# A change to a kernel

A Trainium2 kernel in raw Bass. Each change is traced through the code before it is run; then its result is given, and at the end why.

## The inputs

From the reference program:

~~~python
kernel_name = 'mk_decoder_postln_d1_seqx_r8_d7e14a'
~~~

The reference program's inputs, by name, type and shape:

~~~text
x: float32 [2, 512, 128]
ctx_1024: float32 [2, 154, 128]
L0_attn_wq: float32 [128, 128]
L0_attn_wk: float32 [128, 128]
L0_attn_wv: float32 [128, 128]
L0_attn_in_proj_w: float32 [384, 128]
L0_attn_in_proj_b: float32 [384]
L0_attn_out_w: float32 [128, 128]
L0_attn_out_b: float32 [128]
L0_xattn_Wq: float32 [128, 128]
L0_xattn_bq: float32 [128]
L0_xattn_Wk: float32 [128, 128]
L0_xattn_bk: float32 [128]
L0_xattn_Wv: float32 [128, 128]
L0_xattn_bv: float32 [128]
L0_xattn_Wo: float32 [128, 128]
L0_xattn_bo: float32 [128]
L0_ffn_wg: float32 [8, 128]
L0_ffn_w1: float32 [8, 256, 128]
L0_ffn_w3: float32 [8, 256, 128]
L0_ffn_w2: float32 [8, 128, 256]
~~~

## The kernel

This version passes the check below. Parts that the changes do not touch are left out, as marked.

~~~python
import numpy as np
import concourse.bass as bass
from concourse import mybir
from contextlib import ExitStack
FP32 = mybir.dt.float32
BF16 = mybir.dt.bfloat16
FP32R = mybir.dt.float32r
U32 = mybir.dt.uint32
ALU = mybir.AluOpType
ACT = mybir.ActivationFunctionType
AX = mybir.AxisListType
B, S, D = 2, 512, 128
SC = 154
H, HD = 16, 8
G = 4
NG = H // G
QT = S // 128
E, I = 8, 256
FT = E * I // 128
WC = 4
PARTS = 3
ROWS = PARTS * PARTS * HD
KR = 96
SCP = 160
TAIL = SC - 128
NEG = -1e30
SCALE = float(np.float32(HD) ** np.float32(-0.5))
EPS = 1e-5
NU = 2 * B * NG
W_A = {n: i for i, n in enumerate(["wq", "wk", "wv", "iq", "iqs", "ik", "iks", "iv", "ivs", "out"])}
W_X = {n: i for i, n in enumerate(["q", "qs", "k", "ks", "v", "o"])}
C_CA, C_SA, C_CQ, C_SQ = 0, S, 2 * S, 3 * S
C_CK, C_SK = 4 * S, 4 * S + SC
C_ID = 4 * S + 2 * SC
C_IOTA = C_ID + 128
C_POW = C_IOTA + E
NC32 = C_POW + QT
H_ID, H_MA, H_MB, H_SEL = 0, 128, 256, 384
NC16 = H_SEL + E * 128
def unit(u):
    return u // (B * NG), u // NG % B, u % NG
def a_banks(u):
    if unit(u)[0] == 0:
        out = []
        for i in range(QT):
            n = min(G, QT // (i + 1)) if i < 2 else 1
            for j in range(0, G, n):
                out.append(([(i, j + k) for k in range(n)], 128 * (i + 1)))
        return out
    blocks = [(i, j) for i in range(QT) for j in range(G)]
    return [(blocks[k:k + 3], SC) for k in range(0, QT * G, 3)]
def b_banks(u):
    if unit(u)[0] == 0:
        out = [[(0, j, 0)] for j in range(G)]
        out += [[(1, j, 0), (3, j, S - 128)] for j in range(G)]
        out += [[(2, j, 0), (2, j + 1, 256)] for j in range(0, G, 2)]
        return out
    return [[(0, j, 0)] for j in range(G)] + [[(1, None, 0)]]
def masks(u, kt):
    return 2 * QT * u + {0: 2, 1: 4, 3: 6, 2: 8}[kt]
def a_base(u):
    return sum(len(a_banks(v)) for v in range(u))
def b_base(u):
    return sum(len(b_banks(v)) for v in range(u))
P = dict(second=3.0, pace=4.0, ctx=40.0, gap=8.0, stack=6.0, mt=1.5, b=8.0, bc=6.0, pv=1.0,
         w1=65.0, w3=115.0, w2=60.0, wlead=9.0, wstep=6.0, ln=2.5, cq=1.2)
def make_plan():
    items = []
    n = [0]
    def at(t, kind, *args):
        items.append((t, n[0], kind, args))
        n[0] += 1
    for b in range(B):
        t = -20.0 if b == 0 else P["second"]
        d = 1.0 if b == 0 else P["pace"]
        at(t, "U", b, "q")
        at(t + d, "U", b, "k")
        at(t + 2 * d, "H", b, "q")
        at(t + 3 * d, "H", b, "k")
        at(t + 3 * d + 0.1, "SPLIT", b, "q"); at(t + 3 * d + 0.2, "SPLIT", b, "k")
        at(t + 3 * d + 0.3, "STACK", 0, b)
        at(t + 4 * d, "U", b, "v")
        at(t + 5 * d, "VH", b)
    at(-13.7, "TAIL")
    at(P["ctx"], "CK")
    at(P["ctx"] + 0.1, "STACKCK")
    at(P["ctx"] + 1, "CV")
    start, bt_end, stacked = 0.0, 0.0, {}
    for u in range(NU):
        st, b, g = unit(u)
        na = len(a_banks(u))
        nb = len(b_banks(u))
        if st == 1 and g == 0:
            start = max(start + (P["gap"] if b == 0 else 0), stacked[b] + P["stack"])
        width = max(na, nb)
        for k in range(na):
            at(start + k, "A", u, k)
        at(start + na + P["mt"], "MT", u)
        bt = max(start + na + (P["b"] if st == 0 else P["bc"]), bt_end)
        bt_end = bt + width
        step = width / nb
        for k in range(nb):
            at(bt + (k + 1) * step - 0.7, "B", u, k)
        if st == 0:
            at(bt + 4 * step, "MK", u, 0)
            at(bt + 8 * step, "MK", u, 1)
            at(bt + 8.1 * step, "MK", u, 3)
            at(bt + 10 * step, "MK", u, 2)
            at(bt + 5 * step + P["pv"], "PV", u, 0)
            at(bt + 9 * step + P["pv"], "PV", u, 1)
            at(bt + 9.1 * step + P["pv"], "PV", u, 3)
            at(bt + 10.5 * step + P["pv"], "PV", u, 2)
        else:
            at(bt + 4.5 * step + P["pv"], "PV", u, 0)
            at(bt + 5.5 * step + P["pv"], "PV", u, 1)
        at(bt + width + P["pv"] + 1.5, "POC", u)
        at(bt + width + P["pv"] + 3, "OT", u)
        if g == NG - 1:
            t = bt + width + P["pv"] + 4.5
            at(t, "ONT", st, b)
            at(t + 0.7, "OP", st, b)
            at(t + 0.9, "LN", st, b)
            at(t + P["ln"], "LNX", st, b)
            at(t + 3.5, "XT", st, b)
            if st == 0:
                at(t + 4.5, "CQ", b)
                at(t + 4.5 + P["cq"], "CQ2", b)
                at(t + 4.5 + 2 * P["cq"], "CQ3", b)
                at(t + 4.5 + 2 * P["cq"], "STACK", 1, b)
                stacked[b] = t + 4.5 + 2 * P["cq"]
            else:
                at(t + 4.5, "LG", b)
                at(t + 5.2, "GATE", b)
                at(t + 7.5, "WT", b)
        if u == NU - 1:
            end = bt + width + P["pv"] + 2
        start += width
    at(P["w2"], "W2")
    for c in range(2 * WC):
        t = (P["w1"] if c < WC else P["w3"]) + P["wstep"] * (c % WC)
        at(t - P["wlead"], "WD", c)
        at(t, "WS", c)
    for b in range(B):
        for e in range(E):
            at(end + FT * b + 2 * e - 1.6, "BC", b, e)
        for f in range(FT):
            at(end + FT * b + f, "F1", b, f)
            at(end + FT * b + f + 2.6, "F2", b, f)
        t = end + FT * (b + 1) + 2
        at(t, "YE", b)
        at(t + 0.1, "YT", b)
        at(t + 0.2, "LN", 2, b)
        at(t + 0.25, "LNX", 2, b)
        at(t + 0.3, "OUT", b)
    items.sort(key=lambda x: (x[0], x[1]))
    return [(kind, args) for _, _, kind, args in items]
PLAN = make_plan()
JOBS = {"U": 1, "H": 1, "VH": 1, "CK": 2, "CV": 1, "MT": 1, "OT": 1, "ONT": 1, "OP": 1, "XT": 1,
        "CQ": 2, "LG": 1, "WT": 1, "BC": 1, "YT": 1}
def job_numbers():
    numbers, n = {}, 0
    for item in PLAN:
        if item[0] in JOBS:
            numbers[item] = n
            n += JOBS[item[0]]
    return numbers
JOB = job_numbers()
def layer_kernel(nc, xt_d, x_d, ctxt_d, wa_d, wx_d, wg_d, bcol_d, brow_d, c32_d, c16_d, tail_d, w1_d, w3_d, w2_d, out_d):
    scr_q = nc.dram_tensor("scr_q", [2 * B, NG, PARTS, 32, S], BF16, kind="Internal").ap()
    scr_k = nc.dram_tensor("scr_k", [B, NG, PARTS, 32, S], BF16, kind="Internal").ap()
    scr_c = nc.dram_tensor("scr_c", [B, NG, PARTS, 32, SCP], BF16, kind="Internal").ap()
    ctx = ExitStack()
    with ctx:
        def sb(name, shape, dt=FP32):
            return ctx.enter_context(nc.sbuf_tensor(name, shape, dt))
        def sem(name):
            return ctx.enter_context(nc.semaphore(name))
# ... lines 178 to 186 left out
        c16 = sb("c16", [128, NC16], BF16)
        qst = sb("qst", [KR, B, H, S], BF16)
        kst = []
        wparts = []
        for b in range(B):
            early = nc.sbuf_tensor(f"kst{b}", [KR, H, S], BF16)
            kst.append(early.__enter__())
            early.__exit__(None, None, None)
            wparts.append([sb(f"w{2 * b + 1}{p}", [128, FT * 128], FP32R) for p in ("high", "low")])
        kstc = sb("kstc", [KR, B, H, SCP], BF16)
        early = nc.sbuf_tensor("ab", [128, 2, 2, S], FP32)
        ab = early.__enter__()
        early.__exit__(None, None, None)
        x_high = sb("x_high", [128, B, S], FP32R)
        x_low = sb("x_low", [128, B, S], FP32R)
        part = sb("part", [128, 2, PARTS, S], BF16)
        rest = sb("rest", [128, 2, S])
        partc = sb("partc", [128, PARTS, B, SCP], BF16)
        early = nc.sbuf_tensor("v0", [128, QT, H, 32], FP32)
        v_sb = [early.__enter__()]
        early.__exit__(None, None, None)
        w2 = sb("w2", [128, FT * 128])
        v_sb.append(sb("v1", [128, QT, H, 32]))
        vc_sb = sb("vc_sb", [128, B, H, 32])
        vblk = sb("vblk", [128, B, NG, G, 32])
        negm = sb("negm", [128, 2, QT, G])
        mres = sb("mres", [128, 2, QT, G])
        mpart = sb("mpart", [128, 2, QT, PARTS, G], BF16)
        mrow = sb("mrow", [PARTS * G, 2, S], BF16)
        prob = sb("prob", [128, 2, 5 * S])
        early = nc.sbuf_tensor("prob_more", [128, 2, 5 * S], FP32)
# ... lines 218 to 236 left out
        gpart = sb("gpart", [128, QT, PARTS, E], BF16)
        gT = part[0:PARTS * E, 0, 0:B, :]
        yT = ot_sb[:, :]
        ident = c32[:, C_ID:C_ID + 128]
        iden16 = c16[:, H_ID:H_ID + 128]
        psA = [ctx.enter_context(nc.psum_tensor(f"psA{i}", [128, 512], FP32)) for i in range(2)]
        psB = [ctx.enter_context(nc.psum_tensor(f"psB{i}", [128, 512], FP32)) for i in range(2)]
        psO = [ctx.enter_context(nc.psum_tensor(f"psO{i}", [128, 512], FP32)) for i in range(2)]
        psJ = [ctx.enter_context(nc.psum_tensor(f"psJ{i}", [128, 512], FP32)) for i in range(2)]
# ... lines 246 to 249 left out
        s_x1 = sem("s_x1")
        s_tail = [sem(f"s_tail{i}") for i in range(B + 1)]
        s_zero = sem("s_zero")
        s_xb = sem("s_xb")
        j_full = sem("j_full")
        j_done = [sem("j_done0"), sem("j_done1")]
        s_p1 = sem("s_p1")
        s_p2 = sem("s_p2")
        s_p3 = sem("s_p3")
        s_cp1 = sem("s_cp1")
        s_cp2 = sem("s_cp2")
        s_cres = sem("s_cres")
        s_cp3 = sem("s_cp3")
        s_sw = [sem(f"s_sw{i}") for i in range(7)]
        s_st = [[sem(f"s_st{a}_{g}") for g in range(NG)] for a in range(2 * B)]
        s_ck = sem("s_ck")
        s_a = sem("s_a")
        s_ar = sem("s_ar")
        s_mp = sem("s_mp")
        s_mr = [sem("s_mr0"), sem("s_mr1")]
        s_b = sem("s_b")
        s_e = sem("s_e")
        s_mk = sem("s_mk")
        s_pv = sem("s_pv")
# ... lines 274 to 279 left out
        s_gw = sem("s_gw")
        s_wd = [sem("s_wd0"), sem("s_wd1")]
        s_w2 = sem("s_w2")
        s_wh = sem("s_wh")
        s_wl = sem("s_wl")
        s_xh = sem("s_xh")
        s_sg = sem("s_sg")
        s_h1 = sem("s_h1")
        s_h3 = sem("s_h3")
        s_si = sem("s_si")
        s_gg = sem("s_gg")
        s_y = sem("s_y")
        s_yT = sem("s_yT")
        s_out = sem("s_out")
        s_dve = sem("s_dve")
        s_pool = sem("s_pool")
        block = ctx.enter_context(nc.Block())
        def job_done(eng, *item):
            n = JOB[(item[0], item[1:])] + JOBS[item[0]] - 1
            eng.wait_ge(j_done[n % 2], n // 2 + 1)
        def wait_stacks(eng, st, b, g):
            eng.wait_ge(s_st[2 * st + b][g], 16 * (6 if st == 0 else 3))
            if st == 0:
                eng.wait_ge(s_tail[b], 16 * 4)
            else:
                eng.wait_ge(s_ck, 16 * B * PARTS)
                eng.wait_ge(s_tail[B], 16 * 2 * B)
        def prob_at(u, kt, j):
            if unit(u)[0] == 0:
                half = (prob, prob_more)[j // 2]
                base = j % 2 * 1280 + [0, 512, 1024, 896][kt]
                return half[:, u % 2, base:base + S - 128 * kt]
            n = j if kt == 0 else G
            return prob[:, u % 2, n * S:(n + 1) * S]
        @block.sync
        def _(sp):
            def tails(b):
                for h in range(0, H, 8):
                    sp.dma_start(qst[ROWS:KR, b, h:h + 8, :],
                                 bass.AP(tail_d.tensor, 0, [[2 * S, KR - ROWS], [0, 8], [1, S]])).then_inc(s_tail[b], 16)
                    sp.dma_start(kst[b][ROWS:KR, h:h + 8, :],
                                 bass.AP(tail_d.tensor, S, [[2 * S, KR - ROWS], [0, 8], [1, S]])).then_inc(s_tail[b], 16)
            sp.dma_start(xT[:, 0, :], xt_d[:, 0, :]).then_inc(s_in[0], 16)
            sp.dma_start(wa[:, 0:3, :], wa_d[:, 0:3, :]).then_inc(s_in[0], 16)
            sp.dma_start(wa[:, 3:7, :], wa_d[:, 3:7, :]).then_inc(s_iq, 16)
            tails(0)
            sp.dma_start(xT[:, 1, :], xt_d[:, 1, :]).then_inc(s_x1, 16)
            def tails_c(b):
                for h in range(0, H, 8):
                    sp.dma_start(kstc[ROWS:KR, b, h:h + 8, :],
                                 bass.AP(tail_d.tensor, (KR - ROWS) * 2 * S, [[SCP, KR - ROWS], [0, 8], [1, SCP]])
                                 ).then_inc(s_tail[B], 16)
            def q_rows(st, b, g):
                for a in range(PARTS):
                    off = (((2 * st + b) * NG + g) * PARTS + a) * 32 * S
                    sp.dma_start(qst[PARTS * HD * a:PARTS * HD * (a + 1), b, G * g:G * g + G, :],
                                 bass.AP(scr_q.tensor, off, [[0, PARTS], [G * S, HD], [1, G * S]])
                                 ).then_inc(s_st[2 * st + b][g], 16)
            for kind, args in PLAN:
                if kind == "TAIL":
                    tails(1)
                    for b in range(B):
                        tails_c(b)
                elif kind == "SPLIT":
                    b, w = args
                    n = 2 * b + (w == "k")
                    sp.wait_ge(s_p1, n + 1)
                    sp.wait_ge(s_p2, n + 1)
                    sp.wait_ge(s_p3, n + 1)
                    dst = (scr_k if w == "k" else scr_q)[b]
                    for a in range(PARTS):
                        sp.dma_start(dst[:, a, :, :], part[:, n % 2, a, :]).then_inc(s_sw[n], 16)
                elif kind == "STACK" and args[0] == 0:
                    _, b = args
                    sp.wait_ge(s_sw[2 * b], 16 * PARTS)
                    sp.wait_ge(s_sw[2 * b + 1], 16 * PARTS)
                    for g in range(NG):
                        q_rows(0, b, g)
                        for a in range(PARTS):
                            sp.dma_start(kst[b][PARTS * HD * a:PARTS * HD * (a + 1), G * g:G * g + G, :],
                                         bass.AP(scr_k.tensor, (b * NG + g) * PARTS * 32 * S, [[G * S, PARTS * HD], [1, G * S]])
                                         ).then_inc(s_st[b][g], 16)
                elif kind == "STACKCK":
                    sp.wait_ge(s_cp1, 1)
                    sp.wait_ge(s_cp2, 1)
                    sp.wait_ge(s_cp3, 1)
                    for b in range(B):
                        for a in range(PARTS):
                            sp.dma_start(scr_c[b, :, a, :, :], partc[:, a, b, :]).then_inc(s_sw[4], 16)
                    sp.wait_ge(s_sw[4], 16 * B * PARTS)
                    for b in range(B):
                        for a in range(PARTS):
                            dst = kstc[PARTS * HD * a:PARTS * HD * (a + 1), b, :, :].rearrange("p (g j) t -> p g (j t)", g=NG)
                            src = bass.AP(scr_c.tensor, b * NG * PARTS * 32 * SCP,
                                          [[G * SCP, PARTS * HD], [PARTS * 32 * SCP, NG], [1, G * SCP]])
                            sp.dma_start(dst, src).then_inc(s_ck, 16)
                elif kind == "STACK":
                    _, b = args
                    sp.wait_ge(s_cp1, b + 2)
                    sp.wait_ge(s_cp2, b + 2)
                    sp.wait_ge(s_cp3, b + 2)
                    for a in range(PARTS):
                        sp.dma_start(scr_q[2 + b][:, a, :, :], part[:, b, a, :]).then_inc(s_sw[5 + b], 16)
                    sp.wait_ge(s_e, b_base(NG * (b + 1)))
                    sp.dma_start(qst[ROWS:ROWS + PARTS, b, :, :],
                                 bass.AP(tail_d.tensor, 0, [[2 * S, PARTS], [0, H], [1, S]])).then_inc(s_sw[5 + b], 16)
                    sp.wait_ge(s_sw[5 + b], 16 * (PARTS + 1))
                    for g in range(NG):
                        q_rows(1, b, g)
                elif kind == "MT":
                    u, = args
                    st, b, g = unit(u)
                    job_done(sp, "MT", u)
                    sp.dma_start(qst[ROWS:ROWS + PARTS, b, G * g:G * g + G, :], mrow[:, u % 2, :]).then_inc(s_mr[u % 2], 16)
                elif kind == "WD":
                    c, = args
                    if c >= 2:
                        sp.wait_ge(s_wl, c - 1)
                    cols = slice(c % WC * (FT * 128 // WC), (c % WC + 1) * (FT * 128 // WC))
                    sp.dma_start(stage[:, c % 2, :], (w1_d, w3_d)[c // WC][:, cols]).then_inc(s_wd[c % 2], 16)
                elif kind == "W2":
                    sp.wait_ge(s_pv, NG)
                    sp.dma_start(w2[:, :], w2_d).then_inc(s_w2, 16)
                elif kind == "OUT":
                    b, = args
                    sp.wait_ge(s_x, 4 + b + 1)
                    sp.dma_start(out_d[b].rearrange("(i p) d -> p i d", p=128), x_tok[:, b, :, :]).then_inc(s_out, 16)
            sp.wait_ge(s_out, 16 * B)
        @block.gpsimd
        def _(pool):
            steps = [0]
            def link(ins):
                steps[0] += 1
                ins.then_inc(s_pool, 1)
                pool.wait_ge(s_pool, steps[0])
            pool.dma_start(brow[:, :, :], bass.AP(brow_d.tensor, 0, [[0, 128], [1, 512]])).then_inc(s_row, 16)
            pool.dma_start(x_tok[:, :, :, :], x_d.rearrange("b (i p) d -> p b i d", p=128)).then_inc(s_in[3], 16)
            link(nc.gpsimd.memset(partc[:, :, :, :], 0.0))
            link(nc.gpsimd.memset(v_sb[0][:, :, :, :], 0.0))
            nc.gpsimd.memset(v_sb[0][:, :, :, HD:HD + 1], 1.0).then_inc(s_zero, 1)
            pool.wait_ge(s_in[3], 16)
            pool.wait_ge(s_row, 16)
# ... lines 422 to 424 left out
            link(nc.gpsimd.memset(v_sb[1][:, :, :, :], 0.0))
            nc.gpsimd.memset(v_sb[1][:, :, :, HD:HD + 1], 1.0).then_inc(s_zero, 1)
            link(nc.gpsimd.memset(vc_sb[:, :, :, :], 0.0))
            nc.gpsimd.memset(vc_sb[:, :, :, HD:HD + 1], 1.0).then_inc(s_zero, 1)
            link(nc.gpsimd.memset(vblk[:, :, :, :, :], 0.0))
            for j in range(G):
                nc.gpsimd.memset(vblk[32 * j:32 * j + TAIL, :, :, j, HD:HD + 1], 1.0).then_inc(s_zero, 1)
                pool.wait_ge(s_zero, 3 + j + 1)
            for kind, args in PLAN:
                if kind == "A":
# ... lines 435 to 439 left out
                    if u >= 2:
                        job_done(pool, "MT", u - 2)
                    link(nc.gpsimd.tensor_copy(mpart[:, p, :, 0, :], negm[:, p, :, :]))
                    link(nc.gpsimd.tensor_tensor(mres[:, p, :, :], negm[:, p, :, :], mpart[:, p, :, 0, :], ALU.subtract))
# ... lines 444 to 446 left out
                elif kind == "MK":
                    u, kt = args
                    need = {0: 4, 1: 8, 3: 8, 2: 10}[kt]
                    pool.wait_ge(s_e, b_base(u) + need)
                    base = [0, 512, 1024, 896][kt]
                    for half in (prob, prob_more):
# ... lines 453 to 461 left out
                elif kind == "F1":
                    b, f = args
                    n = FT * b + f
                    pool.wait_ge(s_si, n + 1)
                    job_done(pool, "BC", b, f // 2)
                    if n >= 2:
                        pool.wait_ge(s_gg, n - 1)
                    nc.gpsimd.tensor_tensor(gated[:, n % 2, :], silu[:, n % 2, :], wbc[:, (E * b + f // 2) % 2, :],
                                            ALU.mult).then_inc(s_sg, 1)
                elif kind == "LN":
                    st, b = args
                    n = 2 * st + b
# ... lines 474 to 477 left out
        def _(pe):
            def bank(n):
                if n >= 2:
                    pe.wait_ge(j_done[n % 2], n // 2)
                return psJ[n % 2]
            for item in PLAN:
                kind, args = item
                if kind == "U":
                    b, w = args
                    if w == "q":
                        if b == 0:
                            pe.wait_ge(s_in[0], 16 * 2)
                        else:
                            pe.wait_ge(s_x1, 16)
                    ps = bank(JOB[item])
                    nc.tensor.matmul(ps[:, :], wa[:, W_A["w" + w], :], xT[:, b, :], start=True, stop=True).then_inc(j_full, 1)
                elif kind == "H":
# ... lines 495 to 497 left out
                    if n == 0:
                        pe.wait_ge(s_iq, 16 * 2)
                    job_done(pe, "U", b, w)
                    nc.tensor.matmul(ps[:, :], wa[:, W_A["i" + w], :], ab[:, n % 2, 0, :], start=True, stop=False)
                    nc.tensor.matmul(ps[:, :], wa[:, W_A["i" + w + "s"], :], ab[:, n % 2, 1, :], start=False,
# ... lines 503 to 560 left out
                elif kind == "B":
                    u, k = args
                    st, b, g = unit(u)
                    if k == 0:
                        pe.wait_ge(s_mr[u % 2], 16 * (u // 2 + 1))
                    n = b_base(u) + k
                    if n >= 2:
                        pe.wait_ge(s_e, n - 1)
                    ps = psB[n % 2]
                    blocks = b_banks(u)[k]
# ... lines 571 to 577 left out
                    elif blocks[0][0] == 0:
                        h = G * g + blocks[0][1]
                        nc.tensor.matmul(ps[:, :], kstc[:, b, h, 0:128], qst[:, b, h, :], start=True, stop=True).then_inc(s_b, 1)
                    else:
                        for j in range(G):
# ... lines 583 to 586 left out
                elif kind == "PV":
# ... lines 588 to 599 left out
                    else:
                        pe.wait_ge(s_e, b_base(u) + 4 + kt)
                    if st == 0:
                        for j in range(G):
# ... lines 604 to 643 left out
                elif kind == "CQ":
                    b, = args
                    job_done(pe, "XT", 0, b)
                    for k, w in enumerate(("q", "qs")):
                        ps = bank(JOB[item] + k)
                        nc.tensor.matmul(ps[:, :], wx[:, W_X[w], :], xT[:, b, :], start=True, stop=True).then_inc(j_full, 1)
                elif kind == "LG":
                    b, = args
                    ps = bank(JOB[item])
                    job_done(pe, "XT", 1, b)
                    for i in range(QT):
                        last = nc.tensor.matmul(ps[:, E * i:E * i + E], xT[:, b, 128 * i:128 * i + 128], wg[:, :], start=True, stop=True)
                    last.then_inc(j_full, 1)
                elif kind == "WT":
                    b, = args
                    ps = bank(JOB[item])
# ... lines 660 to 664 left out
                elif kind == "BC":
                    b, e = args
                    ps = bank(JOB[item])
                    job_done(pe, "WT", b)
                    nc.tensor.matmul(ps[:, :], c16[0:PARTS * E, H_SEL + 128 * e:H_SEL + 128 * e + 128], gT[:, b, :],
                                     start=True, stop=True).then_inc(j_full, 1)
                elif kind == "F1":
# ... lines 672 to 676 left out
                    if n < 2:
                        pe.wait_ge(s_ar, a_base(NU))
                        pe.wait_ge(s_e, b_base(NU))
                    if f == 0:
                        job_done(pe, "XT", 1, b)
                    for w, ps, done in ((0, psA, s_h1), (1, psB, s_h3)):
                        if n >= 2:
# ... lines 684 to 688 left out
                elif kind == "F2":
                    b, f = args
                    n = FT * b + f
                    if f == 0:
                        pe.wait_ge(s_po, NU)
                        pe.wait_ge(s_w2, 16)
                    pe.wait_ge(s_gg, n + 1)
                    nc.tensor.matmul(psO[b][:, :], w2[:, 128 * f:128 * f + 128], hid[:, n % 4, :], start=f == 0,
                                     stop=f == FT - 1).then_inc(s_y, 1)
                elif kind == "YT":
# ... lines 699 to 705 left out
        def _(act):
            def bank(n):
                act.wait_ge(j_full, n + 1)
                return psJ[n % 2]
            def free(n, ins):
                ins.then_inc(j_done[n % 2], 1)
# ... lines 712 to 719 left out
            for item in PLAN:
                kind, args = item
                if kind == "H":
# ... lines 723 to 727 left out
                    if n >= 2:
                        act.wait_ge(s_sw[n - 2], 16 * PARTS)
                    nc.scalar.activation(part[:, n % 2, 0, :], ps[:, :], ACT.Identity, bias=bcol[:, n % 2:n % 2 + 1]).then_inc(s_p1, 1)
                    job_done(act, "H", b, w)
                    nc.scalar.activation(part[:, n % 2, 1, :], rest[:, n % 2, :], ACT.Copy).then_inc(s_p2, 1)
                elif kind == "CK":
                    act.wait_ge(s_cres, 1)
                    nc.scalar.activation(partc[:, 0, :, 0:SC], rest[:, 0, 0:B * SC].rearrange("p (b t) -> p b t", b=B),
                                         ACT.Copy).then_inc(s_cp1, 1)
                    act.wait_ge(s_cres, 2)
                    nc.scalar.activation(partc[:, 1, :, 0:SC], rest[:, 1, 0:B * SC].rearrange("p (b t) -> p b t", b=B),
                                         ACT.Copy).then_inc(s_cp2, 1)
                elif kind == "CQ":
                    b, = args
                    if b == 0:
                        act.wait_ge(s_sw[2], 16 * PARTS)
                        act.wait_ge(s_sw[3], 16 * PARTS)
                    act.wait_ge(s_cres, 2 * b + 3)
                    nc.scalar.activation(part[:, b, 0, :], rest[:, 0, :], ACT.Copy).then_inc(s_cp1, 1)
                elif kind == "CQ2":
                    b, = args
                    act.wait_ge(s_cres, 2 * b + 4)
                    nc.scalar.activation(part[:, b, 1, :], rest[:, 1, :], ACT.Copy).then_inc(s_cp2, 1)
                elif kind == "MT":
                    u, = args
                    ps = bank(JOB[item])
                    if u >= 2:
                        act.wait_ge(s_mr[u % 2], 16 * (u // 2))
                    free(JOB[item], nc.scalar.activation(mrow[:, u % 2, :], ps[0:PARTS * G, 0:256].bitcast(BF16), ACT.Copy))
                elif kind == "B":
                    u, k = args
                    st, b, g = unit(u)
                    n = b_base(u) + k
                    if k == 0 and u >= 2:
                        act.wait_ge(s_pv, u - 1)
                    act.wait_ge(s_b, n + 1)
                    ps = psB[n % 2]
                    if st == 0:
                        kt, j, _ = b_banks(u)[k][0]
                        if kt == 2:
                            half = (prob, prob_more)[j // 2]
                            dst = half[:, u % 2, :].rearrange("p (j c) -> p j c", j=2)[:, :, 1024:1280]
                            src = ps[:, :].rearrange("p (j c) -> p j c", j=2)
                        elif kt == 1:
                            half, c = (prob, prob_more)[j // 2], j % 2 * 1280
                            dst, src = half[:, u % 2, c + 512:c + 1024], ps[:, :]
                        else:
                            dst, src = prob_at(u, 0, j), ps[:, :]
                    else:
                        kt, j, _ = b_banks(u)[k][0]
                        dst, src = prob_at(u, kt, j), ps[:, :]
                    nc.scalar.activation(dst, src, ACT.Exp, scale=SCALE).then_inc(s_e, 1)
                elif kind == "POC":
                    u, = args
                    act.wait_ge(s_pv, u + 1)
                    if u >= 2:
                        job_done(act, "OT", u - 2)
                    nc.scalar.activation(po_sb[:, u % 2, :], psO[u % 2][:, :], ACT.Copy).then_inc(s_po, 1)
                elif kind == "ONT":
                    st, b = args
                    ps = bank(JOB[item])
                    if (st, b) != (0, 0):
                        job_done(act, "OP", *divmod(2 * st + b - 1, 2))
                    free(JOB[item], nc.scalar.activation(ot_sb[:, :], ps[:, :], ACT.Copy))
                elif kind == "XT":
                    st, b = args
                    ps = bank(JOB[item])
                    if st == 1:
                        nc.scalar.activation(xT[:, b, :], ps[:, :], ACT.Copy)
                        nc.scalar.activation(x_high[:, b, :], ps[:, :], ACT.Copy).then_inc(s_xh, 1)
                    else:
                        free(JOB[item], nc.scalar.activation(xT[:, b, :], ps[:, :], ACT.Copy))
                elif kind == "WS":
                    c, = args
                    cols = slice(c % WC * (FT * 128 // WC), (c % WC + 1) * (FT * 128 // WC))
                    act.wait_ge(s_wd[c % 2], 16 * (c // 2 + 1))
                    act.wait_ge(s_e, b_base(NG * (c // WC + 1)))
                    nc.scalar.activation(wparts[c // WC][0][:, cols], stage[:, c % 2, :], ACT.Copy).then_inc(s_wh, 1)
                elif kind == "BC":
                    b, e = args
                    n = E * b + e
                    if n == 0:
                        act.wait_ge(s_pv, B * NG)
                    if n >= 2:
                        act.wait_ge(s_sg, 2 * (n - 1))
                    ps = bank(JOB[item])
                    free(JOB[item], nc.scalar.activation(wbc[:, n % 2, :], ps[:, :], ACT.Copy))
                elif kind == "WT":
                    b, = args
                    ps = bank(JOB[item])
                    if b == 0:
                        act.wait_ge(s_sw[6], 16 * (PARTS + 1))
                    free(JOB[item], nc.scalar.activation(gT[:, b, :], ps[0:PARTS * E, 0:256].bitcast(BF16), ACT.Copy))
                elif kind == "GATE":
                    b, = args
                    act.wait_ge(s_gd, b + 1)
# ... lines 824 to 831 left out
                elif kind == "YE":
                    b, = args
                    act.wait_ge(s_y, FT * (b + 1))
                    if b == 1:
                        job_done(act, "YT", 0)
                    nc.scalar.activation(yT, psO[b][:, :], ACT.Copy).then_inc(s_yT, 1)
        @block.vector
        def _(dve):
            steps = [0]
            def link(ins):
                steps[0] += 1
                ins.then_inc(s_dve, 1)
                dve.wait_ge(s_dve, steps[0])
            def bank(n):
                dve.wait_ge(j_full, n + 1)
                return psJ[n % 2]
            def free(n, ins):
                ins.then_inc(j_done[n % 2], 1)
            for item in PLAN:
# ... lines 851 to 862 left out
                elif kind == "H":
                    b, w = args
                    n = 2 * b + (w == "k")
                    ps = bank(JOB[item])
                    dve.wait_ge(s_p1, n + 1)
                    nc.vector.scalar_tensor_tensor(out=rest[:, n % 2, :], in0=ps[:, :], scalar=bcol[:, n % 2:n % 2 + 1],
                                                   in1=part[:, n % 2, 0, :], op0=ALU.add, op1=ALU.subtract).then_inc(j_done[JOB[item] % 2], 1)
                    job_done(dve, *("H", b, w))
                    dve.wait_ge(s_p2, n + 1)
                    nc.vector.tensor_tensor(part[:, n % 2, 2, :], rest[:, n % 2, :], part[:, n % 2, 1, :], ALU.subtract).then_inc(s_p3, 1)
                elif kind == "VH":
                    b, = args
# ... lines 875 to 880 left out
                elif kind == "CK":
                    n = JOB[item]
                    tw = lambda x: x.rearrange("p (b t) -> p b t", b=B)
                    for k, c in enumerate((C_CK, C_SK)):
                        ps = bank(n + k)
                        if k == 0:
                            dve.wait_ge(s_p2, 2 * B)
                            dve.wait_ge(s_p3, 2 * B)
                        ins = nc.vector.scalar_tensor_tensor(out=tw(rest[:, k, 0:B * SC]), in0=tw(ps[:, 0:B * SC]), scalar=bcol[:, 4 + k:5 + k],
                                                             in1=c32[:, c:c + SC].unsqueeze(1).to_broadcast([128, B, SC]), op0=ALU.add, op1=ALU.mult)
# ... lines 891 to 894 left out
                    dve.wait_ge(s_cres, 1)
                    dve.wait_ge(s_cp1, 1)
                    dve.wait_ge(s_zero, 1)
                    nc.vector.tensor_tensor(tw(rest[:, 1, 0:B * SC]), tw(rest[:, 0, 0:B * SC]), partc[:, 0, :, 0:SC], ALU.subtract).then_inc(s_cres, 1)
                    dve.wait_ge(s_cres, 2)
                    dve.wait_ge(s_cp2, 1)
                    nc.vector.tensor_tensor(partc[:, 2, :, 0:SC], tw(rest[:, 1, 0:B * SC]), partc[:, 1, :, 0:SC], ALU.subtract).then_inc(s_cp3, 1)
                elif kind == "CV":
                    ps = bank(JOB[item])
# ... lines 904 to 964 left out
                elif kind == "CQ":
                    b, = args
                    n = JOB[item]
                    for k, c in enumerate((C_CQ, C_SQ)):
                        ps = bank(n + k)
                        if k == 0:
                            dve.wait_ge(s_cp2, b + 1)
                        ins = nc.vector.scalar_tensor_tensor(out=rest[:, k, :], in0=ps[:, :], scalar=bcol[:, 2 + k:3 + k],
                                                             in1=c32[:, c:c + S], op0=ALU.add, op1=ALU.mult)
# ... lines 974 to 977 left out
                elif kind == "CQ2":
                    b, = args
                    dve.wait_ge(s_cres, 2 * b + 3)
                    dve.wait_ge(s_cp1, b + 2)
                    nc.vector.tensor_tensor(rest[:, 1, :], rest[:, 0, :], part[:, b, 0, :], ALU.subtract).then_inc(s_cres, 1)
                elif kind == "CQ3":
                    b, = args
                    dve.wait_ge(s_cres, 2 * b + 4)
                    dve.wait_ge(s_cp2, b + 2)
                    nc.vector.tensor_tensor(part[:, b, 2, :], rest[:, 1, :], part[:, b, 1, :], ALU.subtract).then_inc(s_cp3, 1)
                elif kind == "GATE":
                    b, = args
# ... lines 990 to 1033 left out
_ATTN_Q = [8 * (4 * (p // 32) + p % 4) + p % 32 // 4 for p in range(128)]
# ... lines 1035 to 1070 left out
def kernel(**inputs):
# ... lines 1072 to 1095 left out
    args = [nc.dram_tensor(k + "_dram", v.shape, mybir.dt.from_np(v.dtype), kind="ExternalInput").ap() for k, v in arrays.items()]
    out = nc.dram_tensor("out_dram", (B, S, D), FP32, kind="ExternalOutput").ap()
# ... lines 1098 to 1101 left out
~~~

## The check

Each version is built for the chip and then run in the instruction-level simulator with its race detector on. The run must end, and the outputs must be finite and agree with the reference within bounds. A version can fail by a data race, a semaphore race, a deadlock, NaN or inf, wrong values, a read of memory that it has not written, or a refusal by the build. The simulator fills memory that was never written with NaN and refuses most reads of bytes that still belong to an earlier tile. The race detector takes semaphore waits and drains, with what follows from them, as order. Queue order serves between TensorE's matmuls and transposes, except in the row-tile case below; on another engine it does not order a compute instruction's write after an earlier compute instruction's read, whatever the distance. It also counts as data races, when nothing orders them, two engines on one PSUM bank and 32-partition quadrant, reads included; two matmuls from different row tiles of one tiling mode into one bank and quadrant; and two Pool instructions in which different Q7 cores both read or both write the same 16 partitions, the cores being counted from each operand's start partition. A wait on an engine's compute instruction covers its earlier compute instructions. Most reads of SBUF or PSUM bytes last written under another tensor's name are refused, padding included.

## Change 1, to the kernel above

~~~diff
--- before.py
+++ after.py
@@ -63,7 +63,8 @@
 def b_base(u):
     return sum(len(b_banks(v)) for v in range(u))
 P = dict(second=3.0, pace=4.0, ctx=40.0, gap=8.0, stack=6.0, mt=1.5, b=8.0, bc=6.0, pv=1.0,
-         w1=65.0, w3=115.0, w2=60.0, wlead=9.0, wstep=6.0, ln=2.5, cq=1.2)
+         w1=65.0, w3=115.0, w2=60.0, wlead=9.0, wstep=6.0, ln=3.0, cq=1.5,
+         cq2=2.0, rows=1.5, ont=1.5, op=1.5, xt=2.0, wt=8.0, last=0.45)
 def make_plan():
     items = []
     n = [0]
@@ -78,7 +79,8 @@
         at(t + 2 * d, "H", b, "q")
         at(t + 3 * d, "H", b, "k")
         at(t + 3 * d + 0.1, "SPLIT", b, "q"); at(t + 3 * d + 0.2, "SPLIT", b, "k")
-        at(t + 3 * d + 0.3, "STACK", 0, b)
+        for g in range(NG):
+            at(t + 3 * d + 0.3 + P["rows"] * g, "STACK", 0, b, g)
         at(t + 4 * d, "U", b, "v")
         at(t + 5 * d, "VH", b)
     at(-13.7, "TAIL")
@@ -116,22 +118,28 @@
         at(bt + width + P["pv"] + 1.5, "POC", u)
         at(bt + width + P["pv"] + 3, "OT", u)
         if g == NG - 1:
-            t = bt + width + P["pv"] + 4.5
+            c = P["last"] if u == NU - 1 else 1.0
+            t = bt + width + P["pv"] + 3 + c * P["ont"]
             at(t, "ONT", st, b)
-            at(t + 0.7, "OP", st, b)
-            at(t + 0.9, "LN", st, b)
-            at(t + P["ln"], "LNX", st, b)
-            at(t + 3.5, "XT", st, b)
+            t += c * P["op"]
+            at(t, "OP", st, b)
+            at(t + 0.1, "LN", st, b)
+            t += c * P["ln"]
+            at(t, "LNX", st, b)
+            t += c * P["xt"]
+            at(t, "XT", st, b)
+            t += c * P["cq"]
             if st == 0:
-                at(t + 4.5, "CQ", b)
-                at(t + 4.5 + P["cq"], "CQ2", b)
-                at(t + 4.5 + 2 * P["cq"], "CQ3", b)
-                at(t + 4.5 + 2 * P["cq"], "STACK", 1, b)
-                stacked[b] = t + 4.5 + 2 * P["cq"]
+                at(t, "CQ", b)
+                at(t + P["cq2"], "CQ2", b)
+                at(t + 2 * P["cq2"], "CQ3", b)
+                for g in range(NG):
+                    at(t + 2 * P["cq2"] + P["rows"] * g, "STACK", 1, b, g)
+                stacked[b] = t + 2 * P["cq2"]
             else:
-                at(t + 4.5, "LG", b)
-                at(t + 5.2, "GATE", b)
-                at(t + 7.5, "WT", b)
+                at(t, "LG", b)
+                at(t + c * 0.7, "GATE", b)
+                at(t + c * P["wt"], "WT", b)
         if u == NU - 1:
             end = bt + width + P["pv"] + 2
         start += width
@@ -298,12 +306,12 @@
             n = JOB[(item[0], item[1:])] + JOBS[item[0]] - 1
             eng.wait_ge(j_done[n % 2], n // 2 + 1)
         def wait_stacks(eng, st, b, g):
-            eng.wait_ge(s_st[2 * st + b][g], 16 * (6 if st == 0 else 3))
+            eng.wait_ge(s_st[2 * st + b][g], 16 * (PARTS + 1 if st == 0 else PARTS))
             if st == 0:
-                eng.wait_ge(s_tail[b], 16 * 4)
+                eng.wait_ge(s_tail[b], 16 * 2)
             else:
                 eng.wait_ge(s_ck, 16 * B * PARTS)
-                eng.wait_ge(s_tail[B], 16 * 2 * B)
+                eng.wait_ge(s_tail[B], 16 * B)
         def prob_at(u, kt, j):
             if unit(u)[0] == 0:
                 half = (prob, prob_more)[j // 2]
@@ -314,51 +322,48 @@
         @block.sync
         def _(sp):
             def tails(b):
-                for h in range(0, H, 8):
-                    sp.dma_start(qst[ROWS:KR, b, h:h + 8, :],
-                                 bass.AP(tail_d.tensor, 0, [[2 * S, KR - ROWS], [0, 8], [1, S]])).then_inc(s_tail[b], 16)
-                    sp.dma_start(kst[b][ROWS:KR, h:h + 8, :],
-                                 bass.AP(tail_d.tensor, S, [[2 * S, KR - ROWS], [0, 8], [1, S]])).then_inc(s_tail[b], 16)
+                sp.dma_start(qst[ROWS:KR, b, :, :],
+                             bass.AP(tail_d.tensor, 0, [[2 * S, KR - ROWS], [0, H], [1, S]])).then_inc(s_tail[b], 16)
+                sp.dma_start(kst[b][ROWS:KR, :, :],
+                             bass.AP(tail_d.tensor, S, [[2 * S, KR - ROWS], [0, H], [1, S]])).then_inc(s_tail[b], 16)
             sp.dma_start(xT[:, 0, :], xt_d[:, 0, :]).then_inc(s_in[0], 16)
             sp.dma_start(wa[:, 0:3, :], wa_d[:, 0:3, :]).then_inc(s_in[0], 16)
             sp.dma_start(wa[:, 3:7, :], wa_d[:, 3:7, :]).then_inc(s_iq, 16)
             tails(0)
             sp.dma_start(xT[:, 1, :], xt_d[:, 1, :]).then_inc(s_x1, 16)
-            def tails_c(b):
-                for h in range(0, H, 8):
-                    sp.dma_start(kstc[ROWS:KR, b, h:h + 8, :],
-                                 bass.AP(tail_d.tensor, (KR - ROWS) * 2 * S, [[SCP, KR - ROWS], [0, 8], [1, SCP]])
-                                 ).then_inc(s_tail[B], 16)
             def q_rows(st, b, g):
                 for a in range(PARTS):
                     off = (((2 * st + b) * NG + g) * PARTS + a) * 32 * S
                     sp.dma_start(qst[PARTS * HD * a:PARTS * HD * (a + 1), b, G * g:G * g + G, :],
                                  bass.AP(scr_q.tensor, off, [[0, PARTS], [G * S, HD], [1, G * S]])
                                  ).then_inc(s_st[2 * st + b][g], 16)
+            def k_rows(b, g):
+                off = (b * NG + g) * PARTS * 32 * S
+                sp.dma_start(kst[b][0:ROWS, G * g:G * g + G, :],
+                             bass.AP(scr_k.tensor, off, [[0, PARTS], [G * S, PARTS * HD], [1, G * S]])
+                             ).then_inc(s_st[b][g], 16)
             for kind, args in PLAN:
                 if kind == "TAIL":
                     tails(1)
                     for b in range(B):
-                        tails_c(b)
+                        sp.dma_start(kstc[ROWS:KR, b, :, :],
+                                     bass.AP(tail_d.tensor, (KR - ROWS) * 2 * S, [[SCP, KR - ROWS], [0, H], [1, SCP]])
+                                     ).then_inc(s_tail[B], 16)
                 elif kind == "SPLIT":
                     b, w = args
                     n = 2 * b + (w == "k")
-                    sp.wait_ge(s_p1, n + 1)
-                    sp.wait_ge(s_p2, n + 1)
-                    sp.wait_ge(s_p3, n + 1)
                     dst = (scr_k if w == "k" else scr_q)[b]
-                    for a in range(PARTS):
+                    for a, ready in enumerate((s_p1, s_p2, s_p3)):
+                        sp.wait_ge(ready, n + 1)
                         sp.dma_start(dst[:, a, :, :], part[:, n % 2, a, :]).then_inc(s_sw[n], 16)
                 elif kind == "STACK" and args[0] == 0:
-                    _, b = args
-                    sp.wait_ge(s_sw[2 * b], 16 * PARTS)
-                    sp.wait_ge(s_sw[2 * b + 1], 16 * PARTS)
-                    for g in range(NG):
-                        q_rows(0, b, g)
-                        for a in range(PARTS):
-                            sp.dma_start(kst[b][PARTS * HD * a:PARTS * HD * (a + 1), G * g:G * g + G, :],
-                                         bass.AP(scr_k.tensor, (b * NG + g) * PARTS * 32 * S, [[G * S, PARTS * HD], [1, G * S]])
-                                         ).then_inc(s_st[b][g], 16)
+                    _, b, g = args
+                    if g == 0:
+                        sp.wait_ge(s_sw[2 * b], 16 * PARTS)
+                    q_rows(0, b, g)
+                    if g == 0:
+                        sp.wait_ge(s_sw[2 * b + 1], 16 * PARTS)
+                    k_rows(b, g)
                 elif kind == "STACKCK":
                     sp.wait_ge(s_cp1, 1)
                     sp.wait_ge(s_cp2, 1)
@@ -374,23 +379,16 @@
                                           [[G * SCP, PARTS * HD], [PARTS * 32 * SCP, NG], [1, G * SCP]])
                             sp.dma_start(dst, src).then_inc(s_ck, 16)
                 elif kind == "STACK":
-                    _, b = args
-                    sp.wait_ge(s_cp1, b + 2)
-                    sp.wait_ge(s_cp2, b + 2)
-                    sp.wait_ge(s_cp3, b + 2)
-                    for a in range(PARTS):
-                        sp.dma_start(scr_q[2 + b][:, a, :, :], part[:, b, a, :]).then_inc(s_sw[5 + b], 16)
-                    sp.wait_ge(s_e, b_base(NG * (b + 1)))
-                    sp.dma_start(qst[ROWS:ROWS + PARTS, b, :, :],
-                                 bass.AP(tail_d.tensor, 0, [[2 * S, PARTS], [0, H], [1, S]])).then_inc(s_sw[5 + b], 16)
-                    sp.wait_ge(s_sw[5 + b], 16 * (PARTS + 1))
-                    for g in range(NG):
-                        q_rows(1, b, g)
-                elif kind == "MT":
-                    u, = args
-                    st, b, g = unit(u)
-                    job_done(sp, "MT", u)
-                    sp.dma_start(qst[ROWS:ROWS + PARTS, b, G * g:G * g + G, :], mrow[:, u % 2, :]).then_inc(s_mr[u % 2], 16)
+                    _, b, g = args
+                    if g == 0:
+                        for a, ready in enumerate((s_cp1, s_cp2, s_cp3)):
+                            sp.wait_ge(ready, b + 2)
+                            sp.dma_start(scr_q[2 + b][:, a, :, :], part[:, b, a, :]).then_inc(s_sw[5 + b], 16)
+                        sp.wait_ge(s_e, b_base(NG * (b + 1)))
+                        sp.dma_start(qst[ROWS:ROWS + PARTS, b, :, :],
+                                     bass.AP(tail_d.tensor, 0, [[2 * S, PARTS], [0, H], [1, S]])).then_inc(s_sw[5 + b], 16)
+                        sp.wait_ge(s_sw[5 + b], 16 * (PARTS + 1))
+                    q_rows(1, b, g)
                 elif kind == "WD":
                     c, = args
                     if c >= 2:
@@ -750,10 +748,13 @@
                     nc.scalar.activation(part[:, b, 1, :], rest[:, 1, :], ACT.Copy).then_inc(s_cp2, 1)
                 elif kind == "MT":
                     u, = args
+                    st, b, g = unit(u)
                     ps = bank(JOB[item])
                     if u >= 2:
                         act.wait_ge(s_mr[u % 2], 16 * (u // 2))
                     free(JOB[item], nc.scalar.activation(mrow[:, u % 2, :], ps[0:PARTS * G, 0:256].bitcast(BF16), ACT.Copy))
+                    job_done(act, "MT", u)
+                    act.dma_start(qst[ROWS:ROWS + PARTS, b, G * g:G * g + G, :], mrow[:, u % 2, :]).then_inc(s_mr[u % 2], 16)
                 elif kind == "B":
                     u, k = args
                     st, b, g = unit(u)
~~~

### Trace

**Step 1. Hunks in order.**
- `P`: `ln`, `cq` change. `cq2, rows, ont, op, xt, wt, last` are added. Only plan positions move.
- `make_plan`: `STACK` becomes one item per group `g`. The ONT/OP/LN/LNX/XT/CQ or LG/GATE/WT chain gets new offsets, shortened by `c = 0.45` for the last unit. `stacked[b]` moves.
- `wait_stacks`: targets change for `s_st`, `s_tail[b]`, `s_tail[B]`.
- sync: `tails` issues one DMA per tensor. `tails_c` is inlined as one per `b`. `k_rows` replaces three DMAs into `kst`.
- sync: SPLIT and STACK 1 issue each part after its own semaphore. The MT DMA is removed.
- scalar: MT waits on its own job and issues the `qst` DMA from `mrow`, incrementing `s_mr`.

**Step 2. Semaphore totals.** `q_rows(0,b,g)` gives 3×16 and `k_rows` gives 16, so `s_st[b][g]` ends at 64 = `16 * (PARTS + 1)`. For st=1 there are only the three `q_rows`: 48 = `16 * PARTS`. `tails(b)` makes two DMAs: 32 = `16 * 2`. The kstc tails make one per b: 32 = `16 * B`. Each wait is for the full total, so a partial completion of several DMAs cannot satisfy it. The A code calling `wait_stacks` is left out.

**Step 3. Does `k_rows` deliver the same bytes?** The old copy a put row i of the group at partition 24a+i, i in 0..23, each row G*S = 2048 elements. The new source `[[0, 3], [2048, 24], [1, 2048]]` enumerates r, i, column. The destination `kst[b][0:72, 4g:4g+4, :]` enumerates partition 24r+i, then 2048 adjacent elements. Both hold 72×2048 elements. First trip partition 0 takes row 0, a middle one, 30, takes row 6, and the last, 71, takes row 23. The offset `(b*NG+g)*96*S` is unchanged, and 24×2048 = 96×512 stays inside the group. The destination steps partitions in dim 0 only, and only the source repeats. Values are equal.

**Step 4. Merged tails.** Destination [24,16,512], source `[[2S,24],[0,16],[1,S]]`: the same row repeats for 16 heads instead of twice 8. The kstc form has [24,16,160] on both sides. That is 384 short runs in all, far below the 65,535 descriptors per engine of the Trainium skill's "DMA: Bandwidth & Descriptors".

**Step 5. Early DMA of split parts.** Part a is sent after `ready >= n+1`, with ready = s_p1, s_p2, s_p3 for a = 0, 1, 2. These are the writers of `part[:, n%2, a]`: the two activations and the DVE subtract. Reuse at n=2 waits `s_sw[0] >= 48` on ACT. DVE's write follows s_p1 and s_p2 of n=2, so it is covered through ACT. In STACK 1 the same holds with s_cp1, s_cp2, s_cp3 at b+2: CK gave 1, CQ(0) 2, CQ(1) 3.

**Step 6. STACK 0 reads of scratch.** At g=0 sp waits `s_sw[2b] >= 48`, then runs `q_rows`; it waits `s_sw[2b+1] >= 48`, then runs `k_rows`. For g=1..3 sp has already passed both waits. scr_q and scr_k are complete before any read.

**Step 7. STACK 1 overwrites.** At g=0 sp waits `s_e >= b_base(NG*(b+1))`: 40 for b=0, 80 for b=1. Every B matmul of the batch has then finished reading `qst`. Those matmuls waited `s_mr`, so the ACT-issued MT DMAs into rows 72..74 have landed too. That matters because MT and the row restore write the same rows; they now sit on different queues. The restore is closed by `s_sw[5+b] >= 64` before any q_rows, so A's s_st wait covers it.

**Step 8. MT DMA on ACT.** Does the DMA read `mrow` before the activation ends? `job_done(act, "MT", u)` waits `j_done[n%2] >= n//2+1`, which that activation increments, so no. PE fills job n+2 only after that same value, so no later increment can stand in. Rewriting `mrow[:, u%2]` waits `s_mr >= 16*(u//2)`: 16 at u=2, 112 at u=15, all earlier DMAs of that parity. At most one DMA per s_mr semaphore is in flight. The write into `qst` rows follows the A matmuls: mrow comes from transposed maxima of all A banks (partly left out). ACT is an HWDGE issuer and the copy is BF16 to BF16, so the operand is legal.

**Step 9. Plan times.** na=11, nb=10 for st 0; 6 and 5 for st 1. For u<8, bt = 19+11u. u=3: ONT 68.5, OP 70, LN 70.1, LNX 73, XT 75, CQ 76.5, CQ2 78.5, CQ3 80.5, STACK 80.5..85. For b=1 all are +44, so STACK starts at 124.5. CQ3 and STACK g=0 tie, and CQ3 is inserted first, so sp's wait on s_cp3 looks backwards.
u=8 starts at 96, its stacks done by 85. u=11 has bt 126: ONT 137.5, LG 145.5, WT 153.5. u=12 starts at 130.5, g=3's rows being at 129. u=15 has bt 160.5, so OT 170.5, ONT 171.175, OP 171.85, LNX 173.2, XT 174.1, LG 174.775, GATE 175.09, WT 178.375.
BC(1,0) is at 183.9 and F1(1,0) at 185.5, both later. F2(0,0) at 172.1 follows POC at 169.

**Step 10. Can the moved items deadlock?** WT(0) waits `s_sw[6]`, set at 124.5, before 153.5. WD c precedes WS c by 9 and needs WS c-2, 12 earlier except across the w1/w3 gap, where it is more. Between LG and GATE (0.7, or 0.315) no two further jobs fall, so PE's bank cannot starve on a LG freed at GATE. Pool's LN body is left out. Could it wait on LNX with F1 in between? Old times had F1(0,4) at 173.5 between LN 172.9 and LNX 174.5; the new ones have F1(0,3) at 172.5, the same relation. MK(4,1) at 71.8 now falls between LN and LNX, but PV(4,1) is at 73.9, after LNX, so no cycle through it appears.

**Step 11. Reuse across the wider CQ gaps.** `rest` is held from 76.5 to 80.5; items inside are A, MT, WS, B, MK, PV, and no printed line of theirs writes `rest`. CQ(1) waits `s_cp2 >= 2`, which covers ACT's reads. DVE's own CQ3(0) read is separated from it by 40 time units of DVE work with waits, partly left out. gT at WT(0) overlays `part[:,0,0:2]`: s_sw[6]'s DMAs were issued after sp waited s_sw[5], so the old readers are done.

**Step 12. Weighing.** Counts match, bytes match, and every wait traced points to an earlier plan item. The riskiest new access is ACT's DMA from `mrow` into `qst` rows 72..74. It is closed by `job_done(act, "MT", u)` before it, and by B's `s_mr` wait with sp's `s_e` wait after it. Residual risk lies in left-out bodies of LN, LNX and GATE under the new order. The forecast is a pass.

Verdict before the run: it passes the check (chance of passing: 88 in 100).

### Result

The version passed the check.

## Why change 1 passed

A near version deadlocked:

~~~text
DeadlockException: Deadlock detected!
simulate(): machine quiescent with 28 timeline(s) still parked — deadlock:
  Core 0: ACT waits for PE, PE waits for ACT.
  Core 0: ACT is stuck at I-3004 (Activation, kernel.py:813): j_full (Sem113) is 74 and must be >= 75. PE I-2244 (Matmult, kernel
~~~

From that version to this one:

~~~diff
--- before.py
+++ after.py
@@ -65,5 +65,5 @@
 P = dict(second=3.0, pace=4.0, ctx=40.0, gap=8.0, stack=6.0, mt=1.5, b=8.0, bc=6.0, pv=1.0,
          w1=65.0, w3=115.0, w2=60.0, wlead=9.0, wstep=6.0, ln=3.0, cq=1.5,
-         cq2=2.0, rows=1.5, ont=1.5, op=1.5, xt=2.0, wt=8.0)
+         cq2=2.0, rows=1.5, ont=1.5, op=1.5, xt=2.0, wt=8.0, last=0.45)
 def make_plan():
     items = []
@@ -119,13 +119,15 @@
         at(bt + width + P["pv"] + 3, "OT", u)
         if g == NG - 1:
-            t = bt + width + P["pv"] + 3 + P["ont"]
+            c = P["last"] if u == NU - 1 else 1.0
+            t = bt + width + P["pv"] + 3 + c * P["ont"]
             at(t, "ONT", st, b)
-            t += P["op"]
+            t += c * P["op"]
             at(t, "OP", st, b)
-            at(t + 0.2, "LN", st, b)
-            at(t + P["ln"], "LNX", st, b)
-            t += P["ln"] + P["xt"]
+            at(t + 0.1, "LN", st, b)
+            t += c * P["ln"]
+            at(t, "LNX", st, b)
+            t += c * P["xt"]
             at(t, "XT", st, b)
-            t += P["cq"]
+            t += c * P["cq"]
             if st == 0:
                 at(t, "CQ", b)
@@ -137,6 +139,6 @@
             else:
                 at(t, "LG", b)
-                at(t + 0.7, "GATE", b)
-                at(t + P["wt"], "WT", b)
+                at(t + c * 0.7, "GATE", b)
+                at(t + c * P["wt"], "WT", b)
         if u == NU - 1:
             end = bt + width + P["pv"] + 2
~~~

The schedule was most exposed at the last gate chain. On PE, `BC` of batch 1 waits `job_done(pe, "WT", b)`, and PE itself must issue that `WT` matmul, so `WT` must come first in `PLAN`. Unit 15 has bt 160.5, giving end 169.5 and `BC(1,0)` at 169.5 + 16 − 1.6 = 183.9. With `c = P["last"] if u == NU - 1 else 1.0`, the chain gives LG 174.775 and `WT(1)` 174.775 + 0.45 × 8 = 178.375, which is 5.525 earlier.

The near version had no `c`: ONT 172, OP 173.5, XT 178.5, LG 180, `WT(1)` 188. `BC(1,0)` then preceded it, and PE waited for a job further down its own stream.

The message fits. Of 85 jobs, `WT(1)`, the eight `BC(1,e)` and both `YT` come after that point, so `BC(1,0)` is job 74. ACT's `bank(74)` needs `j_full` 75 and sees 74. The message cuts off PE's instruction; the wait on `WT(1)`, job 78 there, is likely the one. The deciding rule is in the code: an in-order stream must not wait on work it issues later. The rest of the change holds because its semaphore totals match the DMA counts, and `job_done(act, "MT", u)` precedes the read of `mrow`.

On a chip. No chip run of this version is shown, and a pass in the simulator leaves that open.

The trace in hindsight. Step 9 decided it: it recounted the last chain and placed `WT` at 178.375 before "BC(1,0) is at 183.9", though it did not spell out the PE self-wait that makes this order essential.

Step 10 is false in "Old times had F1(0,4) at 173.5 between LN 172.9 and LNX 174.5". The old bt was 155.4, so these are 168.4, 167.8 and 169.4; the order is unchanged. Step 11 is false in "items inside are A, MT, WS, B, MK, PV": POC(4), which ties at 76.5 but sorts after CQ, and OT(4) at 78 also fall there; POC writes `po_sb`, and OT's body is left out. PV does not fall in that window: PV(5,0) ties at 80.5 but sorts after CQ3.

Steps 2, 8, 10 and 11 leaned partly on left-out lines. The pass settles the LN, LNX and GATE doubt for the simulator.

To carry over. When plan times that order in-order engine streams are changed, recompute for the last unit that each job PE waits on, such as `WT` before the first `BC` of its batch, is issued earlier in PE's own stream.
